# A change to a kernel

A Trainium2 kernel in raw Bass for eight cores. Each change is traced through the code before it is run; then its result is given, and at the end why.

## The inputs

From the reference program:

~~~python
kernel_name = 'mk_sandwich_d1_jaxref_1024_32bc75'
def setup_inputs(seed: int = 0):
    np.random.seed(seed)
    _w = jnp.asarray
    def _L0_attn_setup():
        import jax, jax.numpy as jnp
        import numpy as np
        D_MODEL = 1024
        NUM_HEADS = 16
        D_K = D_MODEL // NUM_HEADS
        key = jax.random.key(seed)
        k1, k2, k3, k4, k5 = jax.random.split(key, 5)
        scale = 1.0 / np.sqrt(D_MODEL)
        x = jax.random.normal(k1, (2, 8192, D_MODEL), dtype=jnp.float32)
        W_qkv = jax.random.normal(k2, (D_MODEL, 3 * D_MODEL), dtype=jnp.float32) * scale
        b_qkv = jax.random.normal(k3, (3 * D_MODEL,), dtype=jnp.float32) * 0.01
        W_out = jax.random.normal(k4, (D_MODEL, D_MODEL), dtype=jnp.float32) * scale
        b_out = jax.random.normal(k5, (D_MODEL,), dtype=jnp.float32) * 0.01
        return {'x': x, 'W_qkv': W_qkv, 'b_qkv': b_qkv, 'W_out': W_out, 'b_out': b_out}
    _L0_attn_in = _L0_attn_setup()
    def _L0_ffn_setup():
        import jax, jax.numpy as jnp
        import numpy as np
        NUM_EXPERTS = 8
        HIDDEN = 1024
        FFN = 4096
        BATCH = 2
        SEQ = 2048
        key = jax.random.key(seed)
        k_x, k_g, k_u, k_d = jax.random.split(key, 4)
        scale_in = 1.0 / np.sqrt(HIDDEN)
        scale_mid = 1.0 / np.sqrt(FFN)
        return {'hidden_states': jax.random.normal(k_x, (BATCH, SEQ, HIDDEN), dtype=jnp.float32), 'Wg': jax.random.normal(k_g, (NUM_EXPERTS, HIDDEN, FFN), dtype=jnp.float32) * scale_in, 'Wu': jax.random.normal(k_u, (NUM_EXPERTS, HIDDEN, FFN), dtype=jnp.float32) * scale_in, 'Wd': jax.random.normal(k_d, (NUM_EXPERTS, FFN, HIDDEN), dtype=jnp.float32) * scale_mid}
    _L0_ffn_in = _L0_ffn_setup()
    _d = {
        "L0_attn_x": _L0_attn_in["x"],
        "L0_attn_W_qkv": _L0_attn_in["W_qkv"],
        "L0_attn_b_qkv": _L0_attn_in["b_qkv"],
        "L0_attn_W_out": _L0_attn_in["W_out"],
        "L0_attn_b_out": _L0_attn_in["b_out"],
        "L0_ffn_Wg": _L0_ffn_in["Wg"],
        "L0_ffn_Wu": _L0_ffn_in["Wu"],
        "L0_ffn_Wd": _L0_ffn_in["Wd"],
    }
    _x0 = _d["L0_attn_x"]
    _d["L0_attn_x"] = jax.random.normal(jax.random.fold_in(jax.random.key(seed), 1), (1, 16384, 1024), dtype=_x0.dtype)
    del _x0
    return _d
~~~

## The kernel

This version passes the check below. Lines that stand in the diff are not repeated here, as marked.

~~~python
import numpy as np
from contextlib import ExitStack
import concourse.bass as bass
import concourse.mybir as mybir
from concourse.bass_utils import run_bass_kernel_spmd
F32 = mybir.dt.float32
BF16 = mybir.dt.bfloat16
AF = mybir.ActivationFunctionType
ALU = mybir.AluOpType
AX = mybir.AxisListType
NCORE = 8
T = 2048
NT = 16
D = 1024
NE = 8
FF = 4096
G = 512
NG = FF // G
NJ = T // 512
NGP = NE * NG
NQ = NGP * NJ
EPS = 1e-5
NU = T // 32
LAST = 76
# ... lines 25 to 35 stand in the diff
def l1_tile(i, after):
    g, r = divmod(i - after - 1, 4)
    return g + 8 if r == 0 and 0 <= g < 8 else None
def transposed_order():
    for g in range(4):
        yield ("l1", g)
    for g in range(4, 8):
        yield ("l1", g)
    for i in range(LAST):
        if i < NU:
            yield ("v", i)
        if 0 <= i - 2 < NU:
            yield ("p", i - 2)
        if l1_tile(i, 2) is not None:
            yield ("l1", l1_tile(i, 2))
        if tile_at(i, 15) is not None:
            yield ("l2", tile_at(i, 15))
RING = {key: n for n, key in enumerate(transposed_order())}
def block(q):
    if q < NQ - 1:
        return q // NJ, (q % NJ) * 512, 512
    return NGP - 1, T - 512 + 256 * (q - (NQ - 1)), 256
def d_pieces(q):
# ... lines 59 to 65 stand in the diff
    D_PREV[_n] = _at.get(d_slot(_n))
    _at[d_slot(_n)] = _n
def build():
    nc = bass.Bass("TRN2", target_bir_lowering=False)
    x_d = nc.dram_tensor("x", [T, D], F32, kind="ExternalInput").ap()
    wqkv_d = nc.dram_tensor("wqkv", [6, 128, 8, 512], F32, kind="ExternalInput").ap()
    bqkv_d = nc.dram_tensor("bqkv", [128, 24], F32, kind="ExternalInput").ap()
    wout_d = nc.dram_tensor("wout", [D, D], F32, kind="ExternalInput").ap()
    bout_d = nc.dram_tensor("bout", [D], F32, kind="ExternalInput").ap()
    wg_d = nc.dram_tensor("wg", [NE, D, FF], F32, kind="ExternalInput").ap()
    wu_d = nc.dram_tensor("wu", [NE, D, FF], F32, kind="ExternalInput").ap()
    wd_d = nc.dram_tensor("wd", [NE, FF, D], F32, kind="ExternalInput").ap()
    out_d = nc.dram_tensor("out", [T, D], F32, kind="ExternalOutput").ap()
    xsp_d = nc.dram_tensor("xspill", [T, D], F32, kind="Internal").ap()
    ctx = ExitStack()
    top = 16512
    def at(name, shape, dt, offset):
        return nc.alloc_sbuf_tensor_at(name, shape, dt, offset=offset)
    def new(name, shape, dt, nbytes):
        nonlocal top
        t = at(name, shape, dt, top)
        top += (nbytes + 31) // 32 * 32
        return t
    def sem(name):
        return ctx.enter_context(nc.semaphore(name))
    ident = new("ident", [128, 128], BF16, 256)
    mask8 = new("mask8", [128, 8], BF16, 16)
    maskb = new("maskb", [128, 512], BF16, 1024)
    ones1 = new("ones1", [1, 128], BF16, 256)
    bo_sb = new("bo_sb", [1, D], BF16, 2048)
    bq_sb = new("bq_sb", [128, 24], F32, 96)
    bqs = new("bqs", [128, 8], F32, 32)
    mhalf = new("mhalf", [128, 1], F32, 4)
    st6 = new("st6", [128, 3, 2, 12], F32, 288)
    mv = new("mv", [128, 3, 2, 2], F32, 48)
    rstd = new("rstd", [128, 3, 2], F32, 24)
    shift = new("shift", [128, NT], F32, 64)
    mvf = new("mvf", [128, NT, 2], F32, 128)
    rstdf = new("rstdf", [128, NT], F32, 64)
    bfin = new("bfin", [128, NT], F32, 64)
    nmx = new("nmx", [128, 3, 4], F32, 48)
    ssum = new("ssum", [128, 3, 4], F32, 48)
    rs = new("rs", [128, 3, 4], F32, 48)
    probs = new("probs", [128, 3, 512], BF16, 3072)
    pT = new("pT", [128, 2, 4, 128], BF16, 2048)
    v2 = new("v2", [128, 4, 4, 64], BF16, 2048)
    ln2tok = new("ln2tok", [128, D], BF16, 2048)
# ... lines 113 to 119 stand in the diff
    o = top
    ln1 = new("ln1", [128, 2, D], BF16, 4096)
    silb = at("silb", [128, 2, 512], BF16, o)
    o = top
    wout_sb = new("wout_sb", [128, 8, D], BF16, 16384)
    rel = at("rel", [128, 4, D], F32, o)
    o = top
    wqkv_sb = new("wqkv_sb", [128, 6, 8, 512], BF16, 49152)
    wg_b = at("wg_b", [128, 2, 8, G], BF16, o)
    wu_b = at("wu_b", [128, 2, 8, G], BF16, o + 16384)
    wd_b = at("wd_b", [128, 2, 4, D], BF16, o + 32768)
    o = top
    qT = new("qT", [128, 64, 128], BF16, 16384)
    kT = new("kT", [128, 64, 128], BF16, 16384)
# ... lines 134 to 139 stand in the diff
    ps_s = p_ctx.enter_context(nc.psum_tensor("ps_s", [128, 2, 4, 128], F32))
    ps_c = p_ctx.enter_context(nc.psum_tensor("ps_c", [128, 8, 64], F32))
    ps_o = p_ctx.enter_context(nc.psum_tensor("ps_o", [128, 512], F32))
    p_ctx.close()
    ps_d0 = ctx.enter_context(nc.psum_tensor("ps_d0", [128, 2, 512], F32))
# ... lines 145 to 154 stand in the diff
    s_wq = [sem(f"s_wq{n}") for n in range(6)]
# ... lines 156 to 162 stand in the diff
    s_vc = sem("s_vc")
    s_v = sem("s_v")
    s_g1 = sem("s_g1")
    s_stat = sem("s_stat")
    s_rstd = sem("s_rstd")
    s_l1n = sem("s_l1n")
    s_x1 = sem("s_x1")
    s_l2n = sem("s_l2n")
    s_trp = sem("s_trp")
    s_tre = sem("s_tre")
    s_qmm = sem("s_qmm")
    s_qev = sem("s_qev")
    s_omm = sem("s_omm")
    s_yev = sem("s_yev")
    s_sc = sem("s_sc")
    s_max = sem("s_max")
    s_exp = sem("s_exp")
    s_rec = sem("s_rec")
    s_prob = sem("s_prob")
    s_cmm = sem("s_cmm")
    s_cev = sem("s_cev")
# ... lines 184 to 189 stand in the diff
    s_bf = sem("s_bf")
# ... lines 191 to 206 stand in the diff
            y.dma_start(xsp_t[:, g], xr[:, g % 2]).then_inc(s_spill[g % 2], 16)
            if g + 2 < NT:
# ... lines 209 to 215 stand in the diff
        spill(1)
        load_in(15)
        for g in range(2, NT):
            spill(g)
        y.wait_ge(s_l2n, NT)
        y.wait_ge(s_omm, 2 * NT)
        y.wait_ge(s_spill[0], 16 * 8)
        y.wait_ge(s_spill[1], 16 * 8)
        for t in range(6):
            y.dma_start(rel_rows(t), xsp_t[:, t]).then_inc(s_rel[t % 6], 16)
        for t in range(14):
            y.wait_ge(s_fin, t + 1)
            if t + 6 < NT:
                y.dma_start(rel_rows(t + 6), xsp_t[:, t + 6]).then_inc(s_rel[t % 6], 16)
            y.dma_start(out_t[:, t], acc[:, t]).then_inc(s_out, 16)
        for t in range(14, NT):
            y.wait_ge(s_finv, t - 13)
# ... lines 233 to 253 stand in the diff
            nonlocal n_ln, n_g
            n_ln += 1
            n_g += 1
            g.wait_ge(s_stat, n_ln)
            g.tensor_scalar(dst, var, EPS, None, ALU.add).then_inc(s_g1, 1)
            g.wait_ge(s_g1, n_g)
# ... lines 260 to 278 stand in the diff
                g.wait_ge(s_rec, u + 1)
                pv = probs[:, u % 3].rearrange("p (g k) -> p g k", g=4)
                g.tensor_tensor(pv, pv, rs[:, u % 3].unsqueeze(2).broadcast_to([128, 4, 128]),
                                ALU.mult).then_inc(s_prob, 1)
            if tile_at(i, 13) is not None:
                std_of(2, tile_at(i, 13))
            if tile_at(i, 12) is not None:
# ... lines 286 to 298 stand in the diff
            g.wait_ge(s_rstd, n_ln)
            g.tensor_tensor(bfin[:, t:t + 1], mvf[:, t, 0:1], rstdf[:, t:t + 1], ALU.mult).then_inc(s_g1, 1)
            n_g += 1
            g.wait_ge(s_g1, n_g)
            g.tensor_tensor(bfin[:, t:t + 1], shift[:, t:t + 1], bfin[:, t:t + 1],
                            ALU.subtract).then_inc(s_bf, 1)
        def last_add(t):
            g.wait_ge(s_aff, t + 1)
            g.wait_ge(s_rel[t % 6], 16 * (t // 6 + 1))
            g.tensor_tensor(acc[:, t], acc[:, t], rel_rows(t), ALU.add).then_inc(s_fin, 1)
        for c in range(3):
            for t in range(4 * c, 4 * c + 4):
                last_bias(t)
            for t in range(4 * c, 4 * c + 4):
                last_add(t)
        last_bias(12)
        last_bias(13)
        last_add(12)
        last_bias(14)
        last_add(13)
        last_bias(15)
    def tensor(pe):
        def transpose8(key, src):
            b = RING[key]
            if b >= 2:
                pe.wait_ge(s_tre, b - 1)
            for k in range(8):
                tr = pe.transpose(ps_r[:, b % 2, k], src[:, k * 128:(k + 1) * 128], ident[:])
            tr.then_inc(s_trp, 1)
        def ln1_t(g):
            pe.wait_ge(s_l1n, g + 1)
            transpose8(("l1", g), ln1[:, g % 2])
# ... lines 331 to 338 stand in the diff
                pe.wait_ge(s_wq[k // 4], 16)
            if n >= 2:
                pe.wait_ge(s_qev, n - 1)
            for kd in range(8):
                mm = pe.matmul(ps_q[:, n % 2], wqkv_sb[:, k // 4, kd, (k % 4) * 128:(k % 4 + 1) * 128],
                               ln1T[:, c % 2, kd], start=(kd == 0), stop=(kd == 7))
            mm.then_inc(s_qmm, 1)
        def score(u):
# ... lines 347 to 353 stand in the diff
            for j in range(4):
                mm = pe.matmul(ps_s[:, u % 2, j], qT[half, 4 * w + j], kT[half, 4 * w + j],
                               start=False, stop=(j == 3))
            mm.then_inc(s_sc, 1)
        def v_t(u):
            c, w = divmod(u, 16)
            half = slice(64 * (c % 2), 64 * (c % 2) + 64)
            b = RING[("v", u)]
            pe.wait_ge(s_tre, b - 1)
            for j in range(4):
                tr = pe.transpose(ps_r[:, b % 2, j, 0:64], vT[half, 4 * w + j],
                                  ident[half, 64 * (c % 2):64 * (c % 2) + 64])
            tr.then_inc(s_trp, 1)
        def p_t(u):
            b = RING[("p", u)]
            pe.wait_ge(s_tre, b - 1)
            pe.wait_ge(s_prob, u + 1)
            for j in range(4):
                tr = pe.transpose(ps_r[:, b % 2, j], probs[:, u % 3, j * 128:(j + 1) * 128], ident[:])
            tr.then_inc(s_trp, 1)
        def context(u):
            pe.wait_ge(s_tre, RING[("p", u)] + 1)
            if u % 2 == 0 and u >= 2:
                pe.wait_ge(s_cev, u // 2)
            for j in range(4):
                for par in range(2):
                    mm = pe.matmul(ps_c[64 * par:64 * par + 64, 4 * (u % 2) + j], v2[:, u % 4, j],
                                   pT[:, u % 2, j, 64 * par:64 * par + 64], start=True, stop=True)
            mm.then_inc(s_cmm, 1)
        def out_proj(g, half):
            if half == 0:
                pe.wait_ge(s_cev, 2 * g + 2)
                if g == 0:
                    pe.wait_ge(s_wo, 16)
                    pe.wait_ge(s_bo, 16)
            if 2 * g + half >= 1:
                pe.wait_ge(s_yev, 2 * g + half)
            pe.matmul(ps_o[:], ones1[:], bo_sb[:, half * 512:(half + 1) * 512], start=True, stop=False)
            for k in range(8):
# ... lines 393 to 398 stand in the diff
            par = gp % 2
# ... lines 400 to 452 stand in the diff
                context(i - 3)
            if tile_at(i, 9) is not None:
                out_proj(tile_at(i, 9), 0)
            if tile_at(i, 11) is not None:
# ... lines 457 to 476 stand in the diff
            a.wait_ge(s_qmm, n + 1)
            if k == 0 and c >= 2:
                a.wait_ge(s_trp, RING[("v", 16 * (c - 1) - 1)] + 1)
            for par in range(2):
                src = ps_q[64 * par:64 * par + 64, n % 2].rearrange("p (g t) -> p g t", t=8)
                h = 8 * par + pair
                bias = bqs if kind == 0 else bq_sb
                ev = a.activation(dst[base:base + 64, :, h * 8:h * 8 + 8], src, AF.Identity,
                                  bias=bias[64 * par:64 * par + 64, k:k + 1], scale=0.125 if kind == 0 else 1.0)
            ev.then_inc(s_qev, 1)
        def exps(u):
            a.wait_ge(s_max, u + 1)
            if u >= 3:
                a.wait_ge(s_trp, RING[("p", u - 3)] + 1)
            for j in range(4):
                ex = a.activation(probs[:, u % 3, j * 128:(j + 1) * 128], ps_s[:, u % 2, j], AF.Exp,
                                  bias=nmx[:, u % 3, j:j + 1], scale=1.0, accum_out=ssum[:, u % 3, j:j + 1])
            ex.then_inc(s_exp, 1)
        def y_out(g, half):
            a.wait_ge(s_omm, 2 * g + half + 1)
            if g >= 1 and half == 0:
                a.wait_ge(s_x1, g)
            a.activation(ybuf[:, half * 512:(half + 1) * 512], ps_o[:], AF.Identity).then_inc(s_yev, 1)
        def silu(c):
            a.wait_ge(s_gmm, c + 1)
            if c >= 2:
# ... lines 503 to 527 stand in the diff
                    affine(4 * (q - (NQ - 2)) + kh)
        for t in range(12, NT):
            affine(t)
    def vector(v):
        n_v = 0
        n_ln = 0
        def step(ins):
            nonlocal n_v
            n_v += 1
            ins.then_inc(s_v, 1)
        def statistics(kind, t, src, dst=None):
            v.bn_stats(st6[:, kind, t % 2, 0:6], src[:, 0:512])
            step(v.bn_stats(st6[:, kind, t % 2, 6:12], src[:, 512:1024]))
            v.wait_ge(s_v, n_v)
            v.bn_aggr(mv[:, kind, t % 2] if dst is None else dst, st6[:, kind, t % 2]).then_inc(s_stat, 1)
        def rstd_wait():
            nonlocal n_ln
# ... lines 545 to 556 stand in the diff
            if g >= 2:
                v.wait_ge(s_trp, RING[("l1", g - 2)] + 1)
            v.tensor_scalar(ln1[:, g % 2], rows(g), mv[:, 0, g % 2, 0:1], rstd[:, 0, g % 2:g % 2 + 1],
                            ALU.subtract, ALU.mult).then_inc(s_l1n, 1)
        def l1_evac(g):
# ... lines 562 to 568 stand in the diff
            v.wait_ge(s_yev, 2 * g + 2)
            statistics(1, g, ybuf)
        def residual(g):
            rstd_wait()
            v.wait_ge(s_xr[g % 2], 16 * (g // 2 + 1))
            v.scalar_tensor_tensor(xr[:, g % 2], ybuf[:], rstd[:, 1, g % 2:g % 2 + 1], xr[:, g % 2],
                                   ALU.mult, ALU.add).then_inc(s_x1, 1)
            v.tensor_scalar(shift[:, g:g + 1], mv[:, 1, g % 2, 0:1], rstd[:, 1, g % 2:g % 2 + 1], -1.0,
                            ALU.mult, ALU.mult)
            v.wait_ge(s_x1, g + 1)
            statistics(2, g, xr[:, g % 2])
        def l2_norm(g):
            rstd_wait()
            if g >= 1:
                v.wait_ge(s_trp, RING[("l2", g - 1)] + 1)
            v.tensor_scalar(ln2tok[:], xr[:, g % 2], mv[:, 2, g % 2, 0:1], rstd[:, 2, g % 2:g % 2 + 1],
                            ALU.subtract, ALU.mult).then_inc(s_l2n, 1)
        def l2_evac(g):
            v.wait_ge(s_trp, RING[("l2", g)] + 1)
            v.tensor_copy(ln2T[:, :, g * 128:(g + 1) * 128], ps_r[:, RING[("l2", g)] % 2]).then_inc(s_tre, 1)
        def row_max(u):
            v.wait_ge(s_sc, u + 1)
            v.tensor_reduce(nmx[:, u % 3], ps_s[:, u % 2], AX.X, ALU.max, negate=True).then_inc(s_max, 1)
        def recip(u):
            v.wait_ge(s_exp, u + 1)
            v.reciprocal(rs[:, u % 3], ssum[:, u % 3]).then_inc(s_rec, 1)
        def v_evac(u):
            v.wait_ge(s_trp, RING[("v", u)] + 1)
            if u >= 4:
                v.wait_ge(s_cmm, u - 3)
            v.tensor_copy(v2[:, u % 4], ps_r[:, RING[("v", u)] % 2, 0:4, 0:64]).then_inc(s_tre, 1)
        def p_evac(u):
            v.wait_ge(s_trp, RING[("p", u)] + 1)
            if u >= 2:
                v.wait_ge(s_cmm, u - 1)
            v.tensor_copy(pT[:, u % 2], ps_r[:, RING[("p", u)] % 2, 0:4]).then_inc(s_tre, 1)
        def c_evac(m):
            g, half = divmod(m, 2)
            v.wait_ge(s_cmm, 2 * m + 2)
            if g >= 3:
                v.wait_ge(s_omm, 2 * (g - 2))
            v.tensor_copy(ctxT[:, g % 3, :, half * 64:(half + 1) * 64].rearrange("p k (j t) -> p j k t", t=8),
# ... lines 611 to 623 stand in the diff
            dst = acc[:, 4 * jj + m // 2, (m % 2) * 512:(m % 2 + 1) * 512]
            v.wait_ge(s_dmm, n + 1)
            if gp == 0:
                v.tensor_copy(dst, ps_d[d_slot(n)]).then_inc(s_acc, 1)
            else:
                v.tensor_add(dst, ps_d[d_slot(n)], dst).then_inc(s_acc, 1)
        def last_stats(t):
            v.wait_ge(s_acc, 8 * (NQ - 4) + 2 * t + 2)
            statistics(0, t, acc[:, t], mvf[:, t])
        def last_add(t):
            v.wait_ge(s_aff, t + 1)
# ... lines 635 to 658 stand in the diff
                p_evac(i - 2)
            if l1_tile(i, 2) is not None:
                l1_evac(l1_tile(i, 2))
            if tile_at(i, 15) is not None:
                l2_evac(tile_at(i, 15))
            if tile_at(i, 14) is not None:
                l2_norm(tile_at(i, 14))
            if l1_tile(i, 1) is not None:
                l1_norm(l1_tile(i, 1))
            if tile_at(i, 13) is not None:
                residual(tile_at(i, 13))
            if tile_at(i, 12) is not None:
# ... lines 671 to 682 stand in the diff
            for n in d_pieces(q - 1):
                accumulate(n)
                if n >= 8 * (NQ - 4) and n % 2 == 1:
                    last_stats((n - 8 * (NQ - 4)) // 2)
        for t in range(14, NT):
            last_add(t)
    with nc.Block() as blk:
        blk.gpsimd(gpsimd)
        blk.vector(vector)
        blk.tensor(tensor)
        blk.scalar(scalar)
        blk.sync(sync)
    ctx.close()
    return nc
_cache = {}
def kernel(L0_attn_x, L0_attn_W_qkv, L0_attn_b_qkv, L0_attn_W_out, L0_attn_b_out,
           L0_ffn_Wg, L0_ffn_Wu, L0_ffn_Wd):
    if 'nc' not in _cache:
        _cache['nc'] = build()
    nc = _cache['nc']
    x = np.ascontiguousarray(np.asarray(L0_attn_x, dtype=np.float32).reshape(NCORE * T, D))
    wqkv = np.asarray(L0_attn_W_qkv, dtype=np.float32).reshape(D, 16, 3, 64).transpose(0, 2, 1, 3)
    wqkv = np.ascontiguousarray(wqkv.reshape(8, 128, 6, 512).transpose(2, 1, 0, 3))
    bqkv = np.asarray(L0_attn_b_qkv, dtype=np.float32).reshape(16, 3, 64).transpose(1, 0, 2)
    bqkv = np.ascontiguousarray(bqkv.reshape(24, 128).T)
    wout = np.ascontiguousarray(np.asarray(L0_attn_W_out, dtype=np.float32))
    bout = np.ascontiguousarray(np.asarray(L0_attn_b_out, dtype=np.float32))
    wg = np.ascontiguousarray(np.asarray(L0_ffn_Wg, dtype=np.float32))
    wu = np.ascontiguousarray(np.asarray(L0_ffn_Wu, dtype=np.float32))
    wd = np.ascontiguousarray(np.asarray(L0_ffn_Wd, dtype=np.float32))
    in_maps = []
    for c in range(NCORE):
        in_maps.append({
            "x": np.ascontiguousarray(x[c * T:(c + 1) * T]),
            "wqkv": wqkv, "bqkv": bqkv, "wout": wout, "bout": bout,
            "wg": wg, "wu": wu, "wd": wd,
        })
    res = run_bass_kernel_spmd(nc, in_maps, core_ids=list(range(NCORE)))
    out = np.concatenate([r["out"] for r in res.results], axis=0)
    return out.reshape(1, NCORE * T, D)
~~~

## The check

Each version is built for the chip and then run in the instruction-level simulator with its race detector on. The run must end, and the outputs must be finite and agree with the reference within bounds. A version can fail by a data race, a semaphore race, a deadlock, NaN or inf, wrong values, a read of memory that it has not written, or a refusal by the build. The simulator fills memory that was never written with NaN and refuses most reads of bytes that still belong to an earlier tile. The race detector takes semaphore waits and drains, with what follows from them, as order. Queue order serves between TensorE's matmuls and transposes, except in the row-tile case below; on another engine it does not order a compute instruction's write after an earlier compute instruction's read, whatever the distance. It also counts as data races, when nothing orders them, two engines on one PSUM bank and 32-partition quadrant, reads included; two matmuls from different row tiles of one tiling mode into one bank and quadrant; and two Pool instructions in which different Q7 cores both read or both write the same 16 partitions, the cores being counted from each operand's start partition. A wait on an engine's compute instruction covers its earlier compute instructions. Most reads of SBUF or PSUM bytes last written under another tensor's name are refused, padding included.

## Change 1, to the kernel above

~~~diff
--- before.py
+++ after.py
@@ -25,11 +25,18 @@
 NEG = -1e30
 def l1_at(g):
     return 1 + 4 * (g - 8)
+QKV_START = ([(0, k) for k in range(8)] + [(1, k) for k in range(4)] + [(0, k) for k in range(8, 12)]
+             + [(1, k) for k in range(4, 8)] + [(0, k) for k in range(12, 24)])
 def qkv_pieces(i):
     c, u = divmod(i, 16)
+    if c == 0:
+        return [(1, 8 + u)]
     if c >= NJ - 1:
         return []
-    return [24 * (c + 1) + n for n in range(24 * u // 16, 24 * (u + 1) // 16)]
+    return [(c + 1, n) for n in range(24 * u // 16, 24 * (u + 1) // 16)]
+QKV_ORDER = QKV_START + [p for i in range(NU) for p in qkv_pieces(i)]
+QKV_AT = {p: n for n, p in enumerate(QKV_ORDER)}
+QKV_DONE = [1 + max(QKV_AT[c, k] for k in range(24)) for c in range(NJ)]
 def tile_at(i, first):
     g, r = divmod(i - first, 4)
     return g if r == 0 and 0 <= g < NT else None
@@ -59,7 +66,9 @@
     n = 8 * q if q < NQ else 8 * q - 4
     return range(n, n + (8 if q < NQ - 1 else 4))
 def d_slot(n):
-    return 2 + n % 2 if n < 8 else n % 4
+    return 4 + n % 4 if n < 16 else n % 4
+def early(i):
+    return divmod(i - 48, 2) if 48 <= i < 64 else None
 D_PREV = {}
 _at = {}
 for _n in range(8 * NQ):
@@ -113,7 +122,9 @@
     ybuf = new("ybuf", [128, D], F32, 4096)
     ctxT = new("ctxT", [128, 3, 8, 128], BF16, 6144)
     xr = new("xr", [128, 2, D], F32, 8192)
+    o = top
     ln2T = new("ln2T", [128, 8, T], BF16, 32768)
+    xst = at("xst", [128, 4, D], F32, o)
     o = top
     xin = new("xin", [128, 2, D], F32, 8192)
     hbuf = at("hbuf", [128, 2, 4, 512], BF16, o)
@@ -134,6 +145,9 @@
     vT = new("vT", [128, 64, 128], BF16, 16384)
     ln1T = new("ln1T", [128, 2, 8, 512], BF16, 16384)
     acc = at("acc", [128, NT, D], F32, o)
+    tbuf = at("tbuf", [128, 512], F32, o + 49152)
+    abuf = at("abuf", [128, 512], F32, o + 51200)
+    hbx = at("hbx", [128, 4, 512], BF16, o + 53248)
     p_ctx = ExitStack()
     ps_r = p_ctx.enter_context(nc.psum_tensor("ps_r", [128, 2, 8, 128], BF16))
     ps_q = p_ctx.enter_context(nc.psum_tensor("ps_q", [128, 2, 512], F32))
@@ -145,10 +159,11 @@
     ps_g = ctx.enter_context(nc.psum_tensor("ps_g", [128, 2, 512], F32))
     ps_u = ctx.enter_context(nc.psum_tensor("ps_u", [128, 2, 512], F32))
     ps_d1 = ctx.enter_context(nc.psum_tensor("ps_d1", [128, 2, 512], F32))
-    ps_d = [ps_d0[:, 0], ps_d0[:, 1], ps_d1[:, 0], ps_d1[:, 1]]
+    ps_d = [ps_d0[:, 0], ps_d0[:, 1], ps_d1[:, 0], ps_d1[:, 1], ps_g[:, 0], ps_g[:, 1], ps_u[:, 0], ps_u[:, 1]]
     x_t = x_d.rearrange("(t p) d -> p t d", p=128)
     xsp_t = xsp_d.rearrange("(t p) d -> p t d", p=128)
     out_t = out_d.rearrange("(t p) d -> p t d", p=128)
+    s_xst = [sem(f"s_xst{n}") for n in range(4)]
     s_xin = [sem("s_xin0"), sem("s_xin1")]
     s_xr = [sem("s_xr0"), sem("s_xr1")]
     s_spill = [sem("s_spill0"), sem("s_spill1")]
@@ -156,7 +171,9 @@
     s_bq = sem("s_bq")
     s_wo = sem("s_wo")
     s_bo = sem("s_bo")
-    s_wf = [sem("s_wf0"), sem("s_wf1")]
+    s_wg = [sem("s_wg0"), sem("s_wg1")]
+    s_wu = [sem("s_wu0"), sem("s_wu1")]
+    s_wd = [sem("s_wd0"), sem("s_wd1")]
     s_rel = [sem(f"s_rel{n}") for n in range(6)]
     s_out = sem("s_out")
     s_gc = sem("s_gc")
@@ -184,6 +201,7 @@
     s_gmm = sem("s_gmm")
     s_umm = sem("s_umm")
     s_sil = sem("s_sil")
+    s_a = sem("s_a")
     s_h = sem("s_h")
     s_dmm = sem("s_dmm")
     s_acc = sem("s_acc")
@@ -191,16 +209,18 @@
     s_aff = sem("s_aff")
     s_fin = sem("s_fin")
     s_finv = sem("s_finv")
+    def hid(q):
+        return hbx if q == 2 else hbuf[:, q % 2]
     def rel_rows(t):
         return xr[:, t % 6] if t % 6 < 2 else rel[:, t % 6 - 2]
     def sync(y):
         y.dma_start(xr[:, 0], x_t[:, 0]).then_inc(s_xr[0], 16)
-        y.dma_start(xr[:, 1], x_t[:, 1]).then_inc(s_xr[1], 16)
         y.dma_start(xin[:, 0], x_t[:, 2]).then_inc(s_xin[0], 16)
-        y.dma_start(xin[:, 1], x_t[:, 3]).then_inc(s_xin[1], 16)
-        y.dma_start(bq_sb[:], bqkv_d).then_inc(s_bq, 16)
+        y.wait_ge(s_wq[0], 16)
+        y.dma_start(xst[:, 0], x_t[:, 4]).then_inc(s_xst[0], 16)
+        y.dma_start(xst[:, 2], x_t[:, 6]).then_inc(s_xst[2], 16)
         def load_in(g):
-            y.wait_ge(s_l1n, g - 1)
+            y.wait_ge(s_l1n, g - 1 if g >= 10 else g - 5)
             y.dma_start(xin[:, g % 2], x_t[:, g]).then_inc(s_xin[g % 2], 16)
         def spill(g):
             y.wait_ge(s_x1, g + 1)
@@ -209,7 +229,8 @@
                 y.wait_ge(s_l2n, g + 1)
                 y.wait_ge(s_spill[g % 2], 16 * (g // 2 + 1))
                 y.dma_start(xr[:, g % 2], x_t[:, g + 2]).then_inc(s_xr[g % 2], 16)
-        for g in range(4, 14):
+        y.wait_ge(s_wq[5], 16)
+        for g in range(8, 14):
             load_in(g)
         spill(0)
         load_in(14)
@@ -233,21 +254,14 @@
             y.dma_start(out_t[:, t], acc[:, t]).then_inc(s_out, 16)
         y.wait_ge(s_out, 16 * NT)
     def gpsimd(g):
-        for n in range(6):
-            g.dma_start(wqkv_sb[:, n], wqkv_d[n]).then_inc(s_wq[n], 16)
-            if n == 0:
-                g.memset(ident[:], 0.0).then_inc(s_gc, 1)
-                g.memset(mask8[:], NEG).then_inc(s_gc, 1)
-                g.memset(mhalf[:], -0.5)
-                g.wait_ge(s_gc, 2)
-                g.affine_select(out=ident[:], in_=ident[:], compare_op=ALU.not_equal, fill=1.0, base=0,
-                                pattern=[[-1, 128]], channel_multiplier=1).then_inc(s_gc, 1)
-                for m in range(16):
-                    g.wait_ge(s_gc, 3 + m)
-                    g.affine_select(out=mask8[:], in_=mask8[:], compare_op=ALU.not_equal, fill=0.0, base=-8 * m,
-                                    pattern=[[-1, 8]], channel_multiplier=1).then_inc(s_gc, 1)
-        g.dma_start(bo_sb[:], bout_d[None, :]).then_inc(s_bo, 16)
-        g.dma_start(wout_sb[:], wout_d.rearrange("(k p) e -> p k e", p=128)).then_inc(s_wo, 16)
+        g.memset(ident[:], 0.0).then_inc(s_gc, 1)
+        g.memset(mask8[:], NEG).then_inc(s_gc, 1)
+        g.memset(mhalf[:], -0.5)
+        g.wait_ge(s_gc, 2)
+        g.affine_select(out=ident[:], in_=ident[:], compare_op=ALU.not_equal, fill=1.0, base=0,
+                        pattern=[[-1, 128]], channel_multiplier=1).then_inc(s_gc, 1)
+        g.wait_ge(s_xin[0], 16)
+        g.dma_start(wqkv_sb[:, 0], wqkv_d[0]).then_inc(s_wq[0], 16)
         n_ln = 0
         n_g = 0
         def std(dst, var):
@@ -260,19 +274,32 @@
             g.tensor_tensor(dst, dst, mhalf[:], ALU.pow).then_inc(s_rstd, 1)
         def std_of(kind, t):
             std(rstd[:, kind, t % 2:t % 2 + 1], mv[:, kind, t % 2, 1:2])
-        def weights(gp):
-            par = gp % 2
+        def load_g(gp):
             e, gi = divmod(gp, NG)
-            if gp >= 2:
-                g.wait_ge(s_dmm, 32 * (gp - 1))
-            g.dma_start(wg_b[:, par], wg_d[e].rearrange("(k p) f -> p k f", p=128)[
-                :, :, gi * G:(gi + 1) * G]).then_inc(s_wf[par], 16)
-            g.dma_start(wu_b[:, par], wu_d[e].rearrange("(k p) f -> p k f", p=128)[
-                :, :, gi * G:(gi + 1) * G]).then_inc(s_wf[par], 16)
-            g.dma_start(wd_b[:, par], wd_d[e].rearrange("(k p) f -> p k f", p=128)[
-                :, gi * 4:(gi + 1) * 4, :]).then_inc(s_wf[par], 16)
-        for t in range(8):
+            g.dma_start(wg_b[:, gp % 2], wg_d[e].rearrange("(k p) f -> p k f", p=128)[
+                :, :, gi * G:(gi + 1) * G]).then_inc(s_wg[gp % 2], 16)
+        def load_u(gp):
+            e, gi = divmod(gp, NG)
+            g.dma_start(wu_b[:, gp % 2], wu_d[e].rearrange("(k p) f -> p k f", p=128)[
+                :, :, gi * G:(gi + 1) * G]).then_inc(s_wu[gp % 2], 16)
+        def load_d(gp):
+            e, gi = divmod(gp, NG)
+            g.dma_start(wd_b[:, gp % 2], wd_d[e].rearrange("(k p) f -> p k f", p=128)[
+                :, gi * 4:(gi + 1) * 4, :]).then_inc(s_wd[gp % 2], 16)
+        def columns_read(n):
+            g.wait_ge(s_qmm, QKV_AT[3, 4 * n + 3] + 1)
+        for t in range(4):
             std_of(0, t)
+        for n in range(1, 6):
+            g.dma_start(wqkv_sb[:, n], wqkv_d[n]).then_inc(s_wq[n], 16)
+        for m in range(16):
+            g.wait_ge(s_gc, 3 + m)
+            g.affine_select(out=mask8[:], in_=mask8[:], compare_op=ALU.not_equal, fill=0.0, base=-8 * m,
+                            pattern=[[-1, 8]], channel_multiplier=1).then_inc(s_gc, 1)
+        for t in range(4, 8):
+            std_of(0, t)
+        g.dma_start(bo_sb[:], bout_d[None, :]).then_inc(s_bo, 16)
+        g.dma_start(wout_sb[:], wout_d.rearrange("(k p) e -> p k e", p=128)).then_inc(s_wo, 16)
         for i in range(LAST):
             if 0 <= i - 1 < NU:
                 u = i - 1
@@ -286,13 +313,20 @@
                 std_of(1, tile_at(i, 12))
             if l1_tile(i, 0) is not None:
                 std_of(0, l1_tile(i, 0))
-            if i == 48:
-                g.wait_ge(s_qmm, 96)
-                weights(0)
-            if i == 52:
-                weights(1)
+            if i in (36, 39):
+                columns_read((i - 36) // 3)
+                load_g((i - 36) // 3)
+            if i in (42, 45):
+                columns_read(2 + (i - 42) // 3)
+                load_u((i - 42) // 3)
+            if i in (47, 50):
+                columns_read(4 + (i - 47) // 3)
+                load_d((i - 47) // 3)
         for gp in range(2, NGP):
-            weights(gp)
+            g.wait_ge(s_dmm, 32 * (gp - 1))
+            load_g(gp)
+            load_u(gp)
+            load_d(gp)
         def last_bias(t):
             nonlocal n_g
             std(rstdf[:, t:t + 1], mvf[:, t, 1:2])
@@ -331,8 +365,8 @@
         def ln2_t(g):
             pe.wait_ge(s_l2n, g + 1)
             transpose8(("l2", g), ln2tok[:])
-        def project(n):
-            c, k = divmod(n, 24)
+        def project(c, k):
+            n = QKV_AT[c, k]
             if k == 0:
                 pe.wait_ge(s_tre, RING[("l1", 4 * c + 3)] + 1)
             if c == 0 and k % 4 == 0:
@@ -347,7 +381,9 @@
             c, w = divmod(u, 16)
             half = slice(64 * (c % 2), 64 * (c % 2) + 64)
             if w == 0:
-                pe.wait_ge(s_qev, 24 * (c + 1))
+                pe.wait_ge(s_qev, QKV_DONE[c])
+                if c == 0:
+                    pe.wait_ge(s_vc, 2)
             if u >= 2:
                 pe.wait_ge(s_exp, u - 1)
             pe.matmul(ps_s[:, u % 2].rearrange("p a b -> p (a b)"), ident[:], maskb[:], start=True, stop=False)
@@ -393,6 +429,22 @@
                 mm = pe.matmul(ps_o[:], ctxT[:, g % 3, k], wout_sb[:, k, half * 512:(half + 1) * 512],
                                start=False, stop=(k == 7))
             mm.then_inc(s_omm, 1)
+        def half_piece(c, up):
+            q, kh = divmod(c, 4)
+            if kh == 0 and not up:
+                pe.wait_ge(s_tre, RING[("l2", 4 * q + 3)] + 1)
+            if c == 0:
+                pe.wait_ge(s_qev, 96)
+                pe.wait_ge((s_wu if up else s_wg)[0], 16)
+            elif up:
+                pe.wait_ge(s_h, c)
+            else:
+                pe.wait_ge(s_a, c)
+            w = wu_b if up else wg_b
+            for kd in range(8):
+                mm = pe.matmul(ps_g[:, up], w[:, 0, kd, kh * 128:(kh + 1) * 128],
+                               ln2T[:, kd, q * 512:(q + 1) * 512], start=(kd == 0), stop=(kd == 7))
+            mm.then_inc(s_umm if up else s_gmm, 1)
         def gate_up(q, kh):
             gp, t0, nt = block(q)
             jj = t0 // 512
@@ -400,53 +452,65 @@
             toks = slice(t0, t0 + nt)
             c = 4 * q + kh
             if kh == 0 and jj == 0:
-                pe.wait_ge(s_wf[par], 48 * (gp // 2 + 1))
+                pe.wait_ge(s_wg[par], 16 * (gp // 2 + 1))
             if kh == 0 and gp == 0:
                 pe.wait_ge(s_tre, RING[("l2", 4 * jj + 3)] + 1)
-            if c == 0:
-                pe.wait_ge(s_qev, 96)
+            if c == 8:
+                pe.wait_ge(s_a, 8)
                 pe.wait_ge(s_exp, NU)
-            if c >= 2:
-                pe.wait_ge(s_sil, c - 1)
-                pe.wait_ge(s_h, c - 1)
+            if c in (12, 13):
+                pe.wait_ge(s_acc, 16)
+            pe.wait_ge(s_sil, c - 1)
+            pe.wait_ge(s_h, c - 1)
             for kd in range(8):
                 mm = pe.matmul(ps_g[:, c % 2, 0:nt], wg_b[:, par, kd, kh * 128:(kh + 1) * 128], ln2T[:, kd, toks],
                                start=(kd == 0), stop=(kd == 7))
             mm.then_inc(s_gmm, 1)
+            if kh == 0 and jj == 0:
+                pe.wait_ge(s_wu[par], 16 * (gp // 2 + 1))
             for kd in range(8):
                 mm = pe.matmul(ps_u[:, c % 2, 0:nt], wu_b[:, par, kd, kh * 128:(kh + 1) * 128], ln2T[:, kd, toks],
                                start=(kd == 0), stop=(kd == 7))
             mm.then_inc(s_umm, 1)
-        def down(q):
+        def down_piece(q, m):
+            n = d_pieces(q)[m]
             par = block(q)[0] % 2
-            pe.wait_ge(s_h, 4 * (q + 1))
-            if q == 0:
+            if m == 0:
+                pe.wait_ge(s_h, 4 * (q + 1))
+                if q % 4 == 0 and q < NQ:
+                    pe.wait_ge(s_wd[par], 16 * (q // 8 + 1))
+            if n == 0:
+                pe.wait_ge(s_h, 12)
+            if n == 16:
+                pe.wait_ge(s_tre, len(RING))
                 pe.wait_ge(s_cev, NU // 2)
                 pe.wait_ge(s_yev, 2 * NT)
-            if q == 1:
-                pe.wait_ge(s_tre, len(RING))
-            for m, n in enumerate(d_pieces(q)):
-                if D_PREV[n] is not None:
-                    pe.wait_ge(s_acc, D_PREV[n] + 1)
-                for kh in range(4):
-                    mm = pe.matmul(ps_d[d_slot(n)], hbuf[:, q % 2, kh, (m // 2) * 128:(m // 2 + 1) * 128],
-                                   wd_b[:, par, kh, (m % 2) * 512:(m % 2 + 1) * 512],
-                                   start=(kh == 0), stop=(kh == 3))
-                mm.then_inc(s_dmm, 1)
-        pe.wait_ge(s_gc, 19)
-        pe.wait_ge(s_vc, 1)
+            if D_PREV[n] is not None:
+                pe.wait_ge(s_acc, D_PREV[n] + 1)
+            for kh in range(4):
+                mm = pe.matmul(ps_d[d_slot(n)], hid(q)[:, kh, (m // 2) * 128:(m // 2 + 1) * 128],
+                               wd_b[:, par, kh, (m % 2) * 512:(m % 2 + 1) * 512],
+                               start=(kh == 0), stop=(kh == 3))
+            mm.then_inc(s_dmm, 1)
+        def down(q):
+            for m in range(len(d_pieces(q))):
+                down_piece(q, m)
+        pe.wait_ge(s_gc, 3)
         for g in range(4):
             ln1_t(g)
-        for n in range(24):
-            project(n)
-            if n in (6, 10, 14, 18):
-                ln1_t(4 + (n - 6) // 4)
+        for c, k in QKV_START:
+            if (c, k) == (1, 0):
+                for g in range(4, 8):
+                    ln1_t(g)
+            project(c, k)
         for i in range(LAST):
             if i < NU:
                 score(i)
                 v_t(i)
-            for n in qkv_pieces(i):
-                project(n)
+            for c, k in qkv_pieces(i):
+                project(c, k)
+            if early(i) is not None:
+                half_piece(*early(i))
             if 0 <= i - 2 < NU:
                 p_t(i - 2)
             if 0 <= i - 3 < NU:
@@ -457,20 +521,22 @@
                 out_proj(tile_at(i, 11), 1)
             if l1_tile(i, 2) is not None:
                 ln1_t(l1_tile(i, 2))
-            if i == 72:
-                down(0)
             if tile_at(i, 15) is not None:
                 ln2_t(tile_at(i, 15))
-            if 64 <= i < 72:
-                gate_up((i - 64) // 4, i % 4)
-        for q in range(2, NQ + 1):
+            if 64 <= i < 68:
+                gate_up(2, i - 64)
+            if 68 <= i < 76:
+                n = 2 * (i - 68)
+                down_piece(n // 8, n % 8)
+                down_piece(n // 8, n % 8 + 1)
+        for q in range(3, NQ + 1):
             for kh in range(4):
                 gate_up(q, kh)
             down(q - 1)
         down(NQ)
     def scalar(a):
-        def evacuate(n):
-            c, k = divmod(n, 24)
+        def evacuate(c, k):
+            n = QKV_AT[c, k]
             kind, pair = divmod(k, 8)
             base = 64 * (c % 2)
             dst = (qT, kT, vT)[kind]
@@ -503,25 +569,46 @@
                 a.wait_ge(s_h, c - 1)
             nt = block(c // 4)[2]
             a.activation(silb[:, c % 2, 0:nt], ps_g[:, c % 2, 0:nt], AF.Silu).then_inc(s_sil, 1)
+        def tanh(c):
+            a.wait_ge(s_gmm, c + 1)
+            if c >= 1:
+                a.wait_ge(s_a, c)
+            a.activation(tbuf[:], ps_g[:, 0], AF.Tanh, scale=0.5).then_inc(s_sil, 1)
+        def c_evac(m):
+            g, half = divmod(m, 2)
+            a.wait_ge(s_cmm, 2 * m + 2)
+            a.wait_ge(s_omm, 2 * (g - 2))
+            a.activation(ctxT[:, g % 3, :, half * 64:(half + 1) * 64].rearrange("p k (j t) -> p j k t", t=8),
+                         ps_c[:].rearrange("p j (k t) -> p j k t", t=8), AF.Identity).then_inc(s_cev, 1)
         def affine(t):
             a.wait_ge(s_bf, t + 1)
             a.activation(acc[:, t], acc[:, t], AF.Identity, bias=bfin[:, t:t + 1],
                          scale=rstdf[:, t:t + 1]).then_inc(s_aff, 1)
+        a.dma_start(xr[:, 1], x_t[:, 1]).then_inc(s_xr[1], 16)
+        a.dma_start(xin[:, 1], x_t[:, 3]).then_inc(s_xin[1], 16)
+        a.dma_start(bq_sb[:], bqkv_d).then_inc(s_bq, 16)
+        a.wait_ge(s_wq[0], 16)
+        a.dma_start(xst[:, 1], x_t[:, 5]).then_inc(s_xst[1], 16)
+        a.dma_start(xst[:, 3], x_t[:, 7]).then_inc(s_xst[3], 16)
         a.wait_ge(s_vc, 1)
-        for n in range(24):
-            evacuate(n)
+        for c, k in QKV_START:
+            evacuate(c, k)
         for i in range(LAST):
+            if i % 2 == 1 and 24 <= (i - 5) // 2 < NU // 2:
+                c_evac((i - 5) // 2)
             if i < NU:
                 exps(i)
-            for n in qkv_pieces(i):
-                evacuate(n)
+            for c, k in qkv_pieces(i):
+                evacuate(c, k)
             if tile_at(i, 9) is not None:
                 y_out(tile_at(i, 9), 0)
             if tile_at(i, 11) is not None:
                 y_out(tile_at(i, 11), 1)
-            if 64 <= i < 72:
-                silu(i - 64)
-        for q in range(2, NQ + 1):
+            if early(i) is not None and not early(i)[1]:
+                tanh(early(i)[0])
+            if 64 <= i < 68:
+                silu(i - 56)
+        for q in range(3, NQ + 1):
             for kh in range(4):
                 silu(4 * q + kh)
                 if q >= NQ - 2:
@@ -545,12 +632,14 @@
             n_ln += 1
             v.wait_ge(s_rstd, n_ln)
         def rows(g):
-            return xr[:, g] if g < 2 else xin[:, g % 2]
+            return xr[:, g] if g < 2 else xst[:, g - 4] if 4 <= g < 8 else xin[:, g % 2]
         def l1_stats(g):
             if g < 2:
                 v.wait_ge(s_xr[g], 16)
+            elif 4 <= g < 8:
+                v.wait_ge(s_xst[g - 4], 16)
             else:
-                v.wait_ge(s_xin[g % 2], 16 * (g // 2))
+                v.wait_ge(s_xin[g % 2], 16 * (g // 2 if g < 4 else g // 2 - 2))
             statistics(0, g, rows(g))
         def l1_norm(g):
             rstd_wait()
@@ -562,7 +651,7 @@
             c = g // 4
             v.wait_ge(s_trp, RING[("l1", g)] + 1)
             if c >= 2:
-                v.wait_ge(s_qmm, 24 * (c - 1))
+                v.wait_ge(s_qmm, QKV_DONE[c - 2])
             v.tensor_copy(ln1T[:, c % 2, :, (g % 4) * 128:(g % 4 + 1) * 128],
                           ps_r[:, RING[("l1", g)] % 2]).then_inc(s_tre, 1)
         def y_stats(g):
@@ -611,13 +700,23 @@
                           ps_c[:].rearrange("p j (k t) -> p j k t", t=8)).then_inc(s_cev, 1)
         def hmul(c):
             q, kh = divmod(c, 4)
-            if kh == 0 and q >= 2:
+            if kh == 0 and q >= 3:
                 v.wait_ge(s_dmm, 8 * (q - 1))
             v.wait_ge(s_umm, c + 1)
             v.wait_ge(s_sil, c + 1)
             nt = block(q)[2]
-            v.tensor_tensor(hbuf[:, q % 2, kh, 0:nt], silb[:, c % 2, 0:nt], ps_u[:, c % 2, 0:nt],
+            v.tensor_tensor(hid(q)[:, kh, 0:nt], silb[:, c % 2, 0:nt], ps_u[:, c % 2, 0:nt],
                             ALU.mult).then_inc(s_h, 1)
+        def gate_mul(c):
+            v.wait_ge(s_sil, c + 1)
+            if c >= 1:
+                v.wait_ge(s_h, c)
+            v.scalar_tensor_tensor(abuf[:], tbuf[:], 1.0, ps_g[:, 0], ALU.add, ALU.mult).then_inc(s_a, 1)
+        def up_mul(c):
+            q, kh = divmod(c, 4)
+            v.wait_ge(s_umm, c + 1)
+            v.wait_ge(s_a, c + 1)
+            v.scalar_tensor_tensor(hid(q)[:, kh], abuf[:], 0.5, ps_g[:, 1], ALU.mult, ALU.mult).then_inc(s_h, 1)
         def accumulate(n):
             q, m = divmod(n, 8)
             gp, jj = divmod(q, NJ)
@@ -635,24 +734,42 @@
             v.wait_ge(s_rel[t % 6], 16 * (t // 6 + 1))
             v.tensor_add(acc[:, t], acc[:, t], rel_rows(t)).then_inc(s_finv, 1)
         v.memset(ones1[:], 1.0)
+        l1_stats(0)
+        l1_stats(1)
+        l1_norm(0)
+        l1_stats(2)
+        l1_norm(1)
+        l1_evac(0)
+        l1_stats(3)
+        l1_norm(2)
+        l1_evac(1)
         v.wait_ge(s_bq, 16)
-        v.tensor_scalar_mul(bqs[:], bq_sb[:, 0:8], 0.125)
+        v.tensor_scalar_mul(bqs[:], bq_sb[:, 0:8], 0.125).then_inc(s_vc, 1)
+        l1_norm(3)
+        l1_evac(2)
+        l1_evac(3)
+        for g in range(4, 8):
+            l1_stats(g)
+            if g > 4:
+                l1_evac(g - 1)
+            l1_norm(g)
+        l1_evac(7)
         v.wait_ge(s_gc, 19)
         v.tensor_copy(maskb[:].rearrange("p (a t) -> p a t", t=8),
                       mask8[:].unsqueeze(1).broadcast_to([128, 64, 8])).then_inc(s_vc, 1)
-        for g in range(8):
-            l1_stats(g)
-            l1_norm(g)
-            if g >= 1:
-                l1_evac(g - 1)
-        l1_evac(7)
         for i in range(LAST):
-            if i % 2 == 1 and 0 <= (i - 5) // 2 < NU // 2:
+            if i % 2 == 1 and 0 <= (i - 5) // 2 < 24:
                 c_evac((i - 5) // 2)
             if i < NU:
                 row_max(i)
             if 0 <= i - 1 < NU:
                 recip(i - 1)
+            if early(i - 1) is not None:
+                c, up = early(i - 1)
+                if up:
+                    up_mul(c)
+                else:
+                    gate_mul(c)
             if i < NU:
                 v_evac(i)
             if 0 <= i - 2 < NU:
@@ -671,12 +788,12 @@
                 y_stats(tile_at(i, 12))
             if l1_tile(i, 0) is not None:
                 l1_stats(l1_tile(i, 0))
-            if 64 <= i < 72:
-                hmul(i - 64)
-            if 72 <= i < 76:
-                accumulate(2 * (i - 72))
-                accumulate(2 * (i - 72) + 1)
-        for q in range(2, NQ + 2):
+            if 64 <= i < 68:
+                hmul(i - 56)
+            if 68 <= i < 76:
+                accumulate(2 * (i - 68))
+                accumulate(2 * (i - 68) + 1)
+        for q in range(3, NQ + 2):
             if q <= NQ:
                 for kh in range(4):
                     hmul(4 * q + kh)
~~~

### Trace

1. The diff, hunk by hunk.
- `QKV_START`, `qkv_pieces`, `QKV_AT`, `QKV_DONE`: a new projection order by (c, k).
- `d_slot`, `early`: pieces n < 16 use slots 4..7; i = 48..63 maps to (c, up).
- `xst` over `ln2T`; `tbuf`, `abuf`, `hbx` over `acc`/`ln1T`; `ps_d` gains the `ps_g`/`ps_u` banks.
- Semaphores: `s_xst`, `s_wg`/`s_wu`/`s_wd` for `s_wf`, `s_a`.
- Input DMAs move between the sync and scalar queues; `load_in` starts at 8.
- Pool: constants, loads and `std_of` reordered; weights loaded at i = 36..50.
- PE: `half_piece`, `down_piece`, moved waits.
- Scalar: `tanh`, `c_evac` for m >= 24.
- Vector: new prologue, `gate_mul`, `up_mul`, accumulation at i = 68..75.

2. Projection numbering. START holds 8+4+4+4+12 = 32 pieces. i = 0..15 adds (1,8..23), then 24 for chunk 2 and 24 for chunk 3: 96. `QKV_DONE` = 32, 48, 72, 96. `score` at w = 0 waits `s_qev` for exactly these. `l1_evac` for tiles 8..11 waits `s_qmm` 32 and for 12..15 waits 48, so each `ln1T` half is free. Scalar walks the same list as PE. Project (1,0) needs `s_tre` 8, and `ln1_t(4..7)` stands directly before it.

3. Pool prologue. Is `mhalf` ordered before its `pow`, now that `std_of(0, 0)` precedes the `s_gc, 3+m` waits? In `std`, the `tensor_scalar` comes after the memset, and `g.wait_ge(s_g1, n_g)` waits on it; a wait covers earlier instructions, so yes. PE's `s_gc, 3` needs two memsets and the ident select; the first mask select itself waits for 3, so nothing else can supply it. Mask: `score(0)` adds `s_vc, 2`. Scalar's `s_vc, 1` now means `bqs`, and `s_bq` is covered behind it.

4. Start-up cycle? Pool's first weight load needs only `s_xin[0]` from sync. Scalar starts tiles 1 and 3 before waiting on `s_wq[0]`. Vector runs stats 0, 1, norm 0, stats 2, norm 1, evac 0; PE's transposes need `s_l1n` and `s_gc` 3. `bqs` comes before `l1_norm(3)`, without any PE projection behind it. Pool issues blocks 1..5 after std 3, and std 4..7 after the mask. Vector's gc 19 wait follows evac 7. Every arrow points back.

5. Reuse of `st6`/`mv`/`rstd`. Stats 2 overwrites slot 0 after norm 0's `rstd_wait`, hence after aggr 0. Aggr 2 overwrites `mv` read by norm 0; between them stands `v.wait_ge(s_v, n_v)` on a later bn_stats, which covers norm 0. Pool rewrites `rstd` slot 0 only after `s_stat` 3. The same holds for 3..7.

6. Input buffers. `load_in(8)` waits `s_l1n` 3, so tile 2 has left `xin[0]`; 9 waits 4. Tile 8 waits 16*(4-2) = 32, tile 10 waits 48: matches DMA counts 2 and 3. `xst` fills the first 16384 bytes of `ln2T`. Its last reader is norm 7, long before `l2_evac(0)` at i = 15, which is ordered through PE's `s_trp`. `ln2T` is read only in columns that its own evacuations wrote.

7. Weights. `wg_b[p]` lies on qkv block p, `wu_b[p]` on 2+p, `wd_b[p]` on 4+p. `columns_read(n)` waits for (3,4n+3), the last use of block n. Block 4's last use (3,19) runs at i = 45 and is waited on at 47; (3,23) runs at 47 and is waited on at 50. Pool at 50 needs nothing from a PE iteration that waits on Pool 50. For gp >= 2 the `s_dmm` 32*(gp-1) wait covers gate, up and down readers of gp-2. PE's thresholds: gp = 1 gives 16; gp = 2 gives 32; for `s_wd`, q = 4 gives 16, q = 8 gives 32. Group 0 waits in `half_piece` and at q = 0.

8. PSUM map, taking the allocator to reuse freed banks in order: `ps_d0` on `ps_r`, `ps_g` on `ps_q`, `ps_u` on `ps_s`, `ps_d1` on `ps_c`/`ps_o`. This agrees with the waits of the old code. `half_piece(0)` waits `s_qev` 96, which frees `ps_q`. For c = 1, gate waits `s_a` 1 and up waits `s_h` 1: the readers of the banks are done. c = 8 waits `s_a` 8 and `s_exp` 64; c = 9 waits `s_h` 8, so `up_mul(7)` has left bank 1.

9. Down pieces. n = 0 waits `s_h` 12; hmul 11 waits sil 12, so both `ps_g` and `ps_u` are idle. n = 4 waits `s_acc` 1. c = 12 returns to those banks after `s_acc` 16. n = 16 first touches the `ps_r`/`ps_c`/`ps_o` banks, and the waits on `s_tre`, `s_cev` 32 and `s_yev` 32 stand there.

10. SBUF overlays. `tbuf`, `abuf`, `hbx` cover `ln1T[:, 0]`, whose last reader is chunk 2; qev 96 precedes. They also lie on acc tiles 12 and 13. These are first written by accumulate 24, after `s_dmm` 25; down(2) ended at 24 and was behind `s_h` 12. Accumulates 0..15 write acc 0..7, the bytes of `qT` and `kT`, after score 63. `hbuf` lies on `xin`, whose tile 15 is normalized at i = 30; `up_mul` follows PE. hmul q = 3 waits dmm 16, freeing `hbuf[1]`.

11. Early chain. tanh c waits `s_a` c before rewriting `tbuf`; `gate_mul` c waits `s_h` c before rewriting `abuf`; `up_mul` waits `s_a` c+1. Each vector op has one PSUM input, the limit that the Trainium skill's PSUM page gives. Value: 0.5*x*(1+tanh(x/2)) equals silu. `s_sil` and `s_h` reach 8, then silu and hmul 8 continue.

12. `s_cev` now has two incrementing engines. Can a wait be met by the wrong one? `context(48)` waits `s_cev` 24, all of vector's. Scalar's `c_evac(24)` waits `s_cmm` 50, behind that context. So scalar's first increment follows vector's last, and `ctxT` slots and bank `ps_c` are ordered the same way. The `s_omm` wait goes along.

13. Loop cycles. Scalar at i = 53 needs context 49, PE iteration 52. PE 66 needs hmul 8, vector 64. PE 68 needs hmul 11, vector 67, which needs `ln2_t(13)`, PE 67. `out_proj(15,0)` at 69 needs `c_evac(31)`, scalar 67. PE 70 needs accumulate 0, vector 68. No cycle appears.

14. Weighing. No fault was found. The riskiest access is the early use of the `ps_q` banks and `ln1T` bytes by `half_piece`, `tbuf` and `abuf`, closed by `pe.wait_ge(s_qev, 96)`; next is the split `s_cev`, closed by `context(48)`'s wait. Some unchanged lines are left out, which keeps a little doubt. The forecast is a pass.

Verdict before the run: it passes the check (chance of passing: 87 in 100).

### Result

The version passed the check. It also gave the right result on a Trainium2 chip.

## Why change 1 passed

A near version failed with a data race:

~~~text
RaceCondition: Single-core race (core 0)
WRITE(abuf_86) without proper synchronization with prior op READ(abuf_86) which is DVE instruction #405, but this WRITE is only synchronized with DVE instructions through #403.
Prior Instruction I-1803 : DVE TensorScalarPtr out=[dt.bfloat16@hbuf_71_set:[[4096, 128], [1, 512]]] in=[dt.float32@abuf_86_set:[[512, 128], [1, 512]], 0.5, dt.float32@ps_g_set+512:[[1024, 128], [1, 512]]] op0=AluOpType.mult reverse0=False op1=AluOpType.mult reverse1=False apply_transpose=False is_tensor_scalar_addr=False is_scalar_tensor_tensor=True is_tensor_tensor_scan=False negate_second_output=False  update:S[s_h]++1
[cut]
~~~

From that version to this one:

~~~diff
--- before.py
+++ after.py
@@ -478,5 +478,5 @@
             if m == 0:
                 pe.wait_ge(s_h, 4 * (q + 1))
-                if q % 4 == 0:
+                if q % 4 == 0 and q < NQ:
                     pe.wait_ge(s_wd[par], 16 * (q // 8 + 1))
             if n == 0:
@@ -595,4 +595,6 @@
             evacuate(c, k)
         for i in range(LAST):
+            if i % 2 == 1 and 24 <= (i - 5) // 2 < NU // 2:
+                c_evac((i - 5) // 2)
             if i < NU:
                 exps(i)
@@ -603,6 +605,4 @@
             if tile_at(i, 11) is not None:
                 y_out(tile_at(i, 11), 1)
-            if i % 2 == 1 and 24 <= (i - 5) // 2 < NU // 2:
-                c_evac((i - 5) // 2)
             if early(i) is not None and not early(i)[1]:
                 tanh(early(i)[0])
@@ -710,4 +710,6 @@
         def gate_mul(c):
             v.wait_ge(s_sil, c + 1)
+            if c >= 1:
+                v.wait_ge(s_h, c)
             v.scalar_tensor_tensor(abuf[:], tbuf[:], 1.0, ps_g[:, 0], ALU.add, ALU.mult).then_inc(s_a, 1)
         def up_mul(c):
~~~

The tightest spot is the single scratch buffer `abuf`. On vector, `gate_mul(c)` writes it and `up_mul(c)` reads it. `gate_mul(c+1)` then rewrites it on the same engine. The check's rule decides here: outside TensorE, queue order does not order a write after an earlier read, so a semaphore wait is needed.

The line that supplies it is `if c >= 1: v.wait_ge(s_h, c)` in `gate_mul`. `up_mul(c-1)` raises `s_h` to c, so its read of `abuf` is finished before the rewrite.

The near version lacked that wait. Its message names a read of `abuf_86` by the instruction that multiplies by 0.5 and `ps_g_set+512`, writes `hbuf` and updates `s_h`. That is `up_mul`. The unordered write to `abuf` is `gate_mul`, its only writer; the message does not print that instruction, but no other line writes the buffer. "Only synchronized with DVE instructions through #403" shows that the waits present did not reach read #405.

PE's own wait does not supply the order: `half_piece` for a gate piece waits `s_a`, c, which the previous `gate_mul` raises before `up_mul` reads. So `s_sil` at c + 1 can be reached while that read is open.

The trace in hindsight. The forecast was right. Step 11 decided it: it names `gate_mul` c waiting `s_h` c before rewriting `abuf`, which is the line the near version lacked.

Step 9 rests on two waits together: `s_h` 12, at n = 0, counts hmul's reads of `ps_u`, and hmul 11's own wait for `s_sil` 12 covers silu's reads of `ps_g`, so both are idle as it says.

Step 8 rested on a guess about PSUM placement by the allocator. The pass leaves no unguarded bank overlap reported in the simulator. The chip gave the right result in its own run. Parts of loops left out stayed unseen.

To carry over. When a change adds a single-buffered scratch tile written and read by the same non-TensorE engine, check that each rewrite is ordered after the previous reader by semaphore waits or an explicit drain, with what follows from them: a wait on a semaphore raised by that reader or by a later compute instruction of that engine serves, and a wait only on one raised by the previous writer does not.
